# A change to a kernel

A Trainium2 kernel in raw Bass for eight cores. Each change is traced through the code before it is run; then its result is given, and at the end why.

## The inputs

From the reference program:

~~~python
kernel_name = 'mk_prb_d1_jaxref_2048_b23f8f'
def setup_inputs(seed: int = 0):
    np.random.seed(seed)
    _w = jnp.asarray
    def _L0_attn_setup():
        import jax, jax.numpy as jnp
        import numpy as np
        B, T, HID = (2, 2048, 2048)
        H, KV, D = (32, 8, 64)
        G = H // KV
        WINDOW = 256
        THETA = 10000.0
        def _rotate_half(u):
            u1, u2 = (u[..., :D // 2], u[..., D // 2:])
            return jnp.concatenate([-u2, u1], axis=-1)
        key = jax.random.key(seed)
        ks = jax.random.split(key, 10)
        s_in = 1.0 / np.sqrt(HID)
        s_o = 1.0 / np.sqrt(H * D)
        return {'x': jax.random.normal(ks[0], (B, T, HID), jnp.float32), 'Wq': jax.random.normal(ks[1], (HID, H * D), jnp.float32) * s_in, 'bq': jax.random.normal(ks[2], (H * D,), jnp.float32) * 0.01, 'Wk': jax.random.normal(ks[3], (HID, KV * D), jnp.float32) * s_in, 'bk': jax.random.normal(ks[4], (KV * D,), jnp.float32) * 0.01, 'Wv': jax.random.normal(ks[5], (HID, KV * D), jnp.float32) * s_in, 'bv': jax.random.normal(ks[6], (KV * D,), jnp.float32) * 0.01, 'Wo': jax.random.normal(ks[7], (H * D, HID), jnp.float32) * s_o, 'bo': jax.random.normal(ks[8], (HID,), jnp.float32) * 0.01, 'sinks': jax.random.normal(ks[9], (H,), jnp.float32) * 0.1}
    _L0_attn_in = _L0_attn_setup()
    def _L0_ffn_setup():
        import jax, jax.numpy as jnp
        import numpy as np
        EPS = 1e-05
        def _quant_weight(w):
            scale = jnp.mean(jnp.abs(w)) + EPS
            wq = jnp.clip(jnp.round(w / scale), -1.0, 1.0)
            return (wq, scale)
        def _quant_act(x):
            s = jnp.max(jnp.abs(x), axis=-1, keepdims=True) / 127.0 + EPS
            xq = jnp.clip(jnp.round(x / s), -128.0, 127.0)
            return (xq, s)
        def _qlinear(x, w):
            wq, ws = _quant_weight(w)
            xq, xs = _quant_act(x)
            y = jnp.einsum('bsi,oi->bso', xq, wq)
            return y * xs * ws
        key = jax.random.key(seed)
        k1, k2, k3, k4 = jax.random.split(key, 4)
        H, I = (2048, 8192)
        x = jax.random.normal(k1, (4, 4096, H), dtype=jnp.float32)
        w_gate = jax.random.normal(k2, (I, H), dtype=jnp.float32) * (1.0 / np.sqrt(H))
        w_up = jax.random.normal(k3, (I, H), dtype=jnp.float32) * (1.0 / np.sqrt(H))
        w_down = jax.random.normal(k4, (H, I), dtype=jnp.float32) * (1.0 / np.sqrt(I))
        return {'x': x, 'w_gate': w_gate, 'w_up': w_up, 'w_down': w_down}
    _L0_ffn_in = _L0_ffn_setup()
    _d = {
        "L0_attn_x": _L0_attn_in["x"],
        "L0_attn_Wq": _L0_attn_in["Wq"],
        "L0_attn_bq": _L0_attn_in["bq"],
        "L0_attn_Wk": _L0_attn_in["Wk"],
        "L0_attn_bk": _L0_attn_in["bk"],
        "L0_attn_Wv": _L0_attn_in["Wv"],
        "L0_attn_bv": _L0_attn_in["bv"],
        "L0_attn_Wo": _L0_attn_in["Wo"],
        "L0_attn_bo": _L0_attn_in["bo"],
        "L0_attn_sinks": _L0_attn_in["sinks"],
        "L0_ffn_w_gate": _L0_ffn_in["w_gate"],
        "L0_ffn_w_up": _L0_ffn_in["w_up"],
        "L0_ffn_w_down": _L0_ffn_in["w_down"],
    }
    _x0 = _d["L0_attn_x"]
    _d["L0_attn_x"] = jax.random.normal(jax.random.fold_in(jax.random.key(seed), 1), (8, 2048, 2048), dtype=_x0.dtype)
    del _x0
    return _d
~~~

## The kernel

This version passes the check below. Parts that the changes do not touch are left out, as marked.

~~~python
import numpy as np
import ml_dtypes
import concourse.bass as bass
import concourse.mybir as mybir
from concourse.bass_utils import run_bass_kernel_spmd
from contextlib import ExitStack
F32 = mybir.dt.float32
BF16 = mybir.dt.bfloat16
F8 = mybir.dt.float8e4
AX = mybir.AxisListType.X
AF = mybir.ActivationFunctionType
OP = mybir.AluOpType
# ... lines 13 to 41 left out
def build_nc(T):
# ... lines 43 to 49 left out
        return nc.dram_tensor(name, shape, dt, kind="ExternalInput").ap()
    def scrd(name, shape, dt):
        return nc.dram_tensor(name, shape, dt, kind="Internal").ap()
# ... lines 53 to 59 left out
    c.wg_d = din("wg_r", [32, 128, 4096]); c.wu_d = din("wu_r", [32, 128, 4096])
# ... lines 61 to 74 left out
    def gsb(name, shape, dt):
        return c.ges.enter_context(nc.sbuf_tensor(name, shape, dt))
    c.sem = lambda name: c.ges.enter_context(nc.semaphore(name))
    class DQ:
        def __init__(self, name, nslots):
            self.sems = [c.sem(f"{name}{i}") for i in range(nslots)]
            self.tot = [0] * nslots
        def inc(self, inst, slot=0):
            inst.then_inc(self.sems[slot], 16)
            self.tot[slot] += 16
            return (slot, self.tot[slot])
        def wait(self, eng, mark):
# ... lines 87 to 93 stand in the diff
    c.on1_t = gsb("on1_t", [1, 128], F32)
    c.bq_t = gsb("bq_t", [128, HDCN], F32)
    c.bk_t = gsb("bk_t", [128, 4], F32)
    c.dum = gsb("dum", [128, 8], F32)
    c.eps_t = gsb("eps_t", [128, 1], F32)
# ... lines 99 to 106 left out
def _attn(c):
    nc, blk, T, TCN = c.nc, c.blk, c.T, c.TCN
    cur = [(nc.sbuf_base + 31) // 32 * 32]
    def at(name, shape, dt, nbytes, off=None):
        if off is None:
            off = cur[0]
            cur[0] += (nbytes + 31) // 32 * 32
        return nc.alloc_sbuf_tensor_at(name, shape, dt, offset=off)
# ... lines 115 to 127 left out
    wst = [at(f"wst{i}", [128, 1024], F32, 4096) for i in range(2)]
    wH = [at(f"wH{i}", [128, 2048], BF16, 4096) for i in range(2)]
    wL = [at(f"wL{i}", [128, 2048], BF16, 4096) for i in range(2)]
# ... lines 131 to 152 left out
    oH = [at(f"oH{i}", [128, 512], BF16, 1024) for i in range(2)]
    oL = [at(f"oL{i}", [128, 512], BF16, 1024) for i in range(2)]
    kcH = at("kcH", [128, 1024], BF16, 2048)
# ... lines 156 to 162 stand in the diff
    es1.close()
    es = ExitStack()
    psm = lambda n, s, d=F32: es.enter_context(nc.psum_tensor(n, s, d))
    pS = [psm("pS0", [128, 1024]), psm("pS1", [128, 1024])]
    pP = psm("pP", [128, 1024])
# ... lines 168 to 174 stand in the diff
    t_lq = c.sem("t_lq"); s_lh = c.sem("s_lh"); s_lq = c.sem("s_lq")
    s_ll = c.sem("s_ll"); v_ll = c.sem("v_ll"); v_own = c.sem("v_own"); v_cst = c.sem("v_cst")
    s_wh = c.sem("s_wh"); v_wl = c.sem("v_wl")
# ... lines 178 to 184 left out
    v_z1 = c.sem("v_z1"); s_z1 = c.sem("s_z1")
    mk = {}
    NU = 256
    NG = 261
    G_PRE = (128, 129, 130)
    def unit_of(G):
        if 0 <= G < 128:
            return G
        if 131 <= G < 259:
            return G - 3
        return None
# ... lines 196 to 202 left out
        U = unit_of(G)
# ... lines 204 to 214 left out
    for h in range(2):
        for b in range(16):
            g = b // 4
            q = [(h, "Q", b + 1, 0), (h, "Q", b + 1, 1)]
            if b == 15:
                fill = ([(1, "K", 0, 0), (1, "K", 0, 1), (1, "Q", 0, 0)]
                        if h == 0 else [])
            elif g == 3:
                fill = q
            elif b % 4 == 0:
                fill = q + [(h, "K", g + 1, 0)]
            elif b % 4 == 1:
                fill = [q[0], (h, "K", g + 1, 1), q[1]]
            elif b % 4 == 2:
                fill = q + [(h, "V", g + 1, 0)]
            else:
                fill = [q[0], (h, "V", g + 1, 1), q[1]]
            if h == 0 and b == 0:
                fill = fill[2:]
# ... lines 234 to 245 left out
    end_g = {}
    for h in range(2):
        for b in range(16):
            n = len(bj[h, b])
            for i, j in enumerate(bj[h, b]):
                end_g[j] = g_of(h * 128 + b * 8) + (8 * (i + 1) + n - 1) // n - 1
    for i, j in enumerate(pre1):
        end_g[j] = G_PRE[i]
    jend = {}
    for j, G in end_g.items():
        jend.setdefault(G, []).append(j)
    wblk, wlast = [], {}
    for j, (h, kind, i, ch) in enumerate(jobs):
        if (h, kind, i) not in wlast:
            wblk.append((h, kind, i))
        wlast[h, kind, i] = j
    widx = {w: n for n, w in enumerate(wblk)}
# ... lines 263 to 269 stand in the diff
    def unit(U):
        h, r = U // 128, U % 128
# ... lines 272 to 277 stand in the diff
            if t >= 3:
                eng.wait_ge(v_xn, t - 2)
            mk["x", t] = qX.inc(eng.dma_start(
                out=xb[t % 3][:], in_=c.x_d[t * 128:(t + 1) * 128, :]), t % 3)
        for t in range(2):
            load_x(t)
        for dst, src in [(c.idb_t, c.idb_d), (c.idf_t, c.idf_d), (c.RT_t, c.RT_d),
# ... lines 285 to 292 stand in the diff
                mk["w", i] = qW.inc(eng.dma_start(
                    out=wst[i % 2][:],
                    in_=c.wqkv_d[w_src(n), :, hf * 1024:(hf + 1) * 1024]), i % 2)
        def load_trig(h, ch):
            qT.inc(eng.dma_start(out=cosT[:, ch * 512:(ch + 1) * 512],
                                 in_=c.cos_d[:, (2 * h + ch) * 512:
                                             (2 * h + ch + 1) * 512]), ch)
            mk["trig", h, ch] = qT.inc(eng.dma_start(
                out=sinT[:, ch * 512:(ch + 1) * 512],
                in_=c.sin_d[:, (2 * h + ch) * 512:(2 * h + ch + 1) * 512]), ch)
# ... lines 303 to 322 left out
        for ch in range(2):
            load_trig(0, ch)
        for t in range(TCN + 1):
# ... lines 326 to 333 left out
            if t in (2, 5, 10, 12, 14):
                load_w({2: 1, 5: 2, 10: 3, 12: 4, 14: 5}[t])
        for s in range(2):
# ... lines 337 to 356 stand in the diff
                    eng.wait_ge(t_job, j + 1)
                    for x, d in ((xnh, c.xnh_d), (xnl, c.xnl_d)):
                        mk["xr", ch] = qXr.inc(eng.dma_start(
                            out=x[:, ch * 8192:(ch + 1) * 8192], in_=d[ch]), ch)
            for j in jend.get(G - 3, []):
                h, kind, i, ch = jobs[j]
                if h == 0 and kind == "Q" and i == 15:
                    eng.wait_ge(v_r, j + 1)
                    load_trig(1, ch)
            U = unit_of(G - 2)
            if U is not None and U % 4 == 3:
# ... lines 368 to 371 left out
                for d, o in ((c.oh_d, oH), (c.ol_d, oL)):
                    mk["o", U // 4] = qO.inc(eng.dma_start(
# ... lines 374 to 386 stand in the diff
        def done(ins):
            nown[0] += 1
            ins.then_inc(v_own, 1)
# ... lines 390 to 395 stand in the diff
        def bn(t):
            st = lst[t % 4]
            qX.wait(eng, mk["x", t])
# ... lines 399 to 404 left out
        def ln(t):
# ... lines 406 to 411 left out
            eng.tensor_scalar(out=xn[t % 2][:], in0=xb[t % 3][:], scalar1=mv[:, 0:1],
                              scalar2=mv[:, 3:4], op0=OP.subtract,
                              op1=OP.mult).then_inc(v_xn, 1)
            eng.wait_ge(v_xn, t + 1)
            done(eng.tensor_reduce(out=mv[:, 4:5], in_=xn[t % 2][:], axis=AX, op=OP.max,
                                   apply_absolute_value=True))
# ... lines 418 to 423 left out
        def ln_q(t):
# ... lines 425 to 427 left out
            eng.tensor_scalar(out=xn[t % 2][:], in0=xn[t % 2][:],
                              scalar1=lmv[t % 4][:, 5:6], scalar2=C23, op0=OP.mult,
                              op1=OP.add).then_inc(v_xq, 1)
        def ln_out(t):
            s, tl = t // 4, t % 4
            if t >= 9:
                qNs.wait(eng, mk["ns", t - 1, 1])
# ... lines 435 to 437 left out
                    "p (e x) -> p e x", e=16)[:, 0:8, tl * 128:(tl + 1) * 128]
            else:
# ... lines 440 to 454 stand in the diff
                eng.wait_ge(t_job, j + 1)
                if j >= 2:
# ... lines 457 to 459 left out
                eng.tensor_tensor(out=rb[j % 2][:].rearrange("p (t x) -> p t x", t=4),
                                  in0=pf[j % 2][:].rearrange("p (t x) -> p t x", t=4),
                                  in1=bsl, op=OP.add).then_inc(v_r, 1)
# ... lines 463 to 467 left out
            qT.wait(eng, mk["trig", h, ch])
            if j >= 1:
                eng.wait_ge(v_r, j)
            eng.tensor_tensor(out=rt2[:], in0=pf[j % 2][:],
                              in1=sinT[:, ch * 512:(ch + 1) * 512],
                              op=OP.mult).then_inc(v_jf, 1)
            eng.wait_ge(v_jf, j + 1)
            eng.wait_ge(p_cos, k + 1)
            eng.tensor_tensor(out=rb[j % 2][:], in0=rb[j % 2][:], in1=rt2[:],
                              op=OP.add).then_inc(v_r, 1)
        def job_out(j):
            h, kind, i, ch = jobs[j]
            if kind == "Q":
                hi, lo = qH[i % 2], qL[i % 2]
            elif kind == "K":
                hi, lo = kH[i % 2], kL[i % 2]
            else:
                hi, lo = vH[i % 2], vL[i % 2]
            sl = slice(ch * 512, (ch + 1) * 512)
            eng.wait_ge(s_hi, j + 1)
            eng.tensor_tensor(out=lo[:, sl], in0=rb[j % 2][:], in1=hi[:, sl],
                              op=OP.subtract).then_inc(v_fin, 1)
        bn(0)
        bn(1)
        for t in range(TCN + 1):
            if t < TCN:
                ln(t)
# ... lines 495 to 501 stand in the diff
                job_out(t - 9)
            if t in (6, 8):
# ... lines 504 to 510 left out
        def p_lo(U):
# ... lines 512 to 514 left out
            eng.tensor_tensor(
# ... lines 516 to 518 left out
                op=OP.subtract).then_inc(v_pl, 1)
# ... lines 520 to 533 left out
        def recips(U):
            for hd in range(2):
                eng.wait_ge(s_ex, 2 * U + hd + 1)
                eng.reciprocal(out=smt[U % 2][:, 4 + hd:5 + hd],
                               in_=smt[U % 2][:, 2 + hd:3 + hd]).then_inc(v_rc, 1)
        def o_lo(U):
            k = (U // 4) % 2
            sl = slice((U % 4) * 128, (U % 4 + 1) * 128)
            eng.wait_ge(s_oh, U + 1)
            eng.tensor_tensor(out=oL[k][:, sl],
                              in0=pP[:, 0:128],
                              in1=oH[k][:, sl], op=OP.subtract).then_inc(v_ol, 1)
        for G in range(-1, NG):
            pu, ns = prev_u(G), next_s(G)
            if pu is not None:
# ... lines 549 to 572 stand in the diff
    @blk.scalar
    def _(eng):
        eng.wait_ge(v_cst, 1)
        def std(t):
            eng.wait_ge(v_bn, t + 1)
            eng.activation(out=lmv[t % 4][:, 2:3], in_=lmv[t % 4][:, 1:2], func=AF.Sqrt,
                           bias=c.eps_t[:], scale=1.0).then_inc(s_std, 1)
        def x_hi(t):
# ... lines 581 to 584 left out
            eng.activation(out=xhb[t % 2][:], in_=xn[t % 2][:], func=AF.Copy, bias=0.0,
                           scale=1.0).then_inc(s_xh, 1)
        def x_q(t):
# ... lines 588 to 590 left out
            eng.activation(out=xqb[:], in_=xn[t % 2][:], func=AF.Copy, bias=-C23,
                           scale=1.0).then_inc(s_xq, 1)
        def half_of(ap, e0):
            return ap.rearrange("p (e x) -> p e x", e=16)[:, e0:e0 + 8, :]
        def ln_hi(t):
            s, tl = t // 4, t % 4
            for i in range(2):
# ... lines 598 to 601 left out
                else:
                    if i == 0 and t >= 9:
                        qNs.wait(eng, mk["ns", t - 1, 0])
                    dst = half_of(sth[:], 8 * i)
                eng.activation(out=dst, in_=pln[i][:].rearrange("p (e x) -> p e x", e=8),
                               func=AF.Copy, bias=0.0, scale=1.0).then_inc(s_lh, 1)
        def ln_lo(t):
# ... lines 609 to 613 left out
            else:
                if t >= 9:
                    qNs.wait(eng, mk["ns", t - 1, 1])
                dst = half_of(stl[:], 8)
            eng.activation(out=dst, in_=pln[3][:].rearrange("p (e x) -> p e x", e=8),
                           func=AF.Copy, bias=0.0, scale=1.0).then_inc(s_ll, 1)
        def ln_xq(t):
            for i in range(2):
                eng.wait_ge(t_lq, 2 * t + i + 1)
                if i == 0 and t >= 2:
                    qXs.wait(eng, mk["xs", t - 2])
# ... lines 625 to 640 stand in the diff
                return
            k = qk_idx[j]
            bias = c.bq_t[:, i:i + 1] if kind == "Q" else c.bk_t[:, i:i + 1]
            eng.wait_ge(t_job, j + 1)
            if j >= 2 and j - 2 in qk_idx:
                eng.wait_ge(t_rt, qk_idx[j - 2] + 1)
                eng.wait_ge(p_cos, qk_idx[j - 2] + 1)
            eng.activation(out=qs[j % 2][:], in_=pf[j % 2][:], func=AF.Identity,
                           bias=bias, scale=1.0).then_inc(s_qs, 1)
        def job_hi(j):
            h, kind, i, ch = jobs[j]
            sl = slice(ch * 512, (ch + 1) * 512)
# ... lines 653 to 658 left out
            else:
                hi = (kH if kind == "K" else vH)[i % 2]
                if h == 0 and i == 1:
                    for r in range(2):
                        qNs.wait(eng, mk["ns", TCN - 1, r])
                n = 128 * h + 32 * (i - 1)
                if n > 0:
                    eng.wait_ge(t_s if kind == "K" else t_av, n)
                if h == 1 or i >= 2:
                    eng.wait_ge(p_car, min(i - 1, 4) if h == 0 else 4)
            eng.activation(out=hi[:, sl], in_=rb[j % 2][:], func=AF.Copy, bias=0.0,
                           scale=1.0).then_inc(s_hi, 1)
        std(0)
        std(1)
        for t in range(TCN + 1):
# ... lines 674 to 679 left out
                std(t + 2)
            if t < TCN:
                ln_hi(t)
# ... lines 683 to 689 stand in the diff
                job_hi(t - 8)
            if t in (5, 6):
                q_in(t - 5)
            if t >= 9 and t - 7 < NPRE:
                q_in(t - 7)
        def p_hi(U):
# ... lines 696 to 700 left out
            eng.activation(
                out=ptH[U % 2][:].rearrange("p (h x) -> p h x", h=2)[:, :, c0:384],
                in_=pP[:].rearrange("p (h x) -> p h x", h=2)[:, :, c0:384],
                func=AF.Copy, bias=0.0, scale=1.0).then_inc(s_ph, 1)
        def exps(U):
# ... lines 706 to 710 left out
            for hd in range(2):
                eng.activation(out=pb[U % 2][:, hd * 392 + c0:hd * 392 + 385],
                               in_=pS[U % 2][:, hd * 512 + c0:hd * 512 + 385],
                               func=AF.Exp, bias=smt[U % 2][:, hd:hd + 1], scale=1.0,
                               accum_out=smt[U % 2][:, 2 + hd:3 + hd]).then_inc(s_ex, 1)
        def o_hi(U):
            k = (U // 4) % 2
            eng.wait_ge(t_av, U + 1)
            if U >= 8 and U % 4 == 0:
                qO.wait(eng, mk["o", U // 4 - 2])
            eng.activation(out=oH[k][:, (U % 4) * 128:(U % 4 + 1) * 128],
                           in_=pP[:, 0:128],
                           func=AF.Copy, bias=0.0, scale=1.0).then_inc(s_oh, 1)
        for G in range(-1, NG):
# ... lines 725 to 749 stand in the diff
    def _(eng):
        def x_lo(t):
# ... lines 752 to 754 left out
            eng.tensor_tensor(out=xlb[t % 2][:], in0=xn[t % 2][:], in1=xhb[t % 2][:],
                              op=OP.subtract).then_inc(p_xl, 1)
        def cos_part(j):
            if j not in qk_idx:
                return
            h, kind, i, ch = jobs[j]
            eng.wait_ge(s_qs, qk_idx[j] + 1)
            if j >= 2:
                eng.wait_ge(s_hi, j - 1)
                eng.wait_ge(v_fin, j - 1)
            qT.wait(eng, mk["trig", h, ch])
            eng.tensor_tensor(out=rb[j % 2][:], in0=qs[j % 2][:],
                              in1=cosT[:, ch * 512:(ch + 1) * 512],
                              op=OP.mult).then_inc(p_cos, 1)
        def carry(j):
            h, kind, i, ch = jobs[j]
# ... lines 771 to 782 left out
        for t in range(TCN + 1):
            if t < TCN:
                x_lo(t)
            if t in (5, 6):
                cos_part(t - 5)
            if t >= 9 and t - 7 < NPRE:
                cos_part(t - 7)
        def norm(U):
            h, b, tl, t, nk = unit(U)
            c0 = (3 - nk) * 128
            for hd in range(2):
                sl = slice(hd * 392 + c0, hd * 392 + 384)
                eng.wait_ge(v_rc, 2 * U + hd + 1)
                eng.tensor_scalar(out=pb[U % 2][:, sl], in0=pb[U % 2][:, sl],
                                  scalar1=smt[U % 2][:, 4 + hd:5 + hd], scalar2=None,
# ... lines 798 to 807 stand in the diff
                for j in range(NPRE):
                    carry(j)
            for j in jend.get(G - 3, []):
# ... lines 811 to 813 left out
    def _(eng):
        qC.wait(eng, mk["consts"])
        def ln_tr(t, i, src, sem):
# ... lines 817 to 839 left out
        pend = []
        def rope(force=False):
            while pend and (force or pend[0][1] <= 0):
                j = pend.pop(0)[0]
                eng.wait_ge(s_qs, qk_idx[j] + 1)
                eng.matmul(pf[j % 2][:], c.RT_t[:], qs[j % 2][:], start=True,
                           stop=True).then_inc(t_rt, 1)
        def job_begin(j):
# ... lines 848 to 855 stand in the diff
                eng.wait_ge(s_lh, 8 * (ch + 1))
                eng.wait_ge(s_ll, 4 * (ch + 1))
                eng.wait_ge(v_ll, 4 * (ch + 1))
            if h == 1 and kind == "K":
                qXr.wait(eng, mk["xr", ch])
        def job_mm(j, k):
            h, kind, i, ch = jobs[j]
            wi = widx[h, kind, i] % 2
            if kind == "V":
                tl, r = k // 48, k % 48
                kt, ps = r // 3, r % 3
                w = (wL if ps == 1 else wH)[wi][:, kt * 128:(kt + 1) * 128]
                o = ch * 8192 + kt * 512 + tl * 128
                x = (xnl if ps == 2 else xnh)[:, o:o + 128]
# ... lines 870 to 875 stand in the diff
            return eng.matmul(pf[j % 2][:], w, x, start=(k == 0), stop=(k == 47))
        state = [0, 0]
        def fill(ticks, stop_at):
            while ticks > 0 and state[0] < stop_at:
                j = state[0]
                per = 1 if jobs[j][1] == "V" else 4
                tot = 192 // per
                if state[1] == 0:
                    job_begin(j)
                n = min(ticks // per, tot - state[1])
                for k in range(state[1], state[1] + n):
                    ins = job_mm(j, k)
                ticks -= n * per
                state[1] += n
                if state[1] == tot:
                    ins.then_inc(t_job, 1)
                    state[0], state[1] = j + 1, 0
                    for p in pend:
                        p[1] = 0
                    if j in qk_idx:
                        pend.append([j, 1])
            rope()
            for p in pend:
                p[1] -= 1
        def whole(j):
            for _ in range(4):
                fill(48, j + 1)
        for t in range(5):
            ln_t(t)
# ... lines 905 to 909 left out
        rope(True)
# ... lines 911 to 972 left out
        def avs(U):
            h, b, tl, t, nk = unit(U)
            g = b // 4
            eng.wait_ge(v_fin, jpos[h, "V", g, tl // 4] + 1)
            eng.wait_ge(v_pl, U + 1)
            for kc in range(3 - nk, 3):
                for ps in range(3):
                    for hd in range(2):
                        sl = tl - 2 + kc
# ... lines 982 to 995 left out
        for G in range(0, NG):
            pu, ns, U = prev_u(G), next_s(G), unit_of(G)
            if G in G_PRE:
                if pu is not None:
                    avs(pu)
                whole(pre1[G - G_PRE[0]])
                if ns is not None:
                    rope(True)
                    scores(ns)
                continue
            if ns is not None:
                scores(ns)
            n, stop_at = 0, 0
            if U is not None:
                own = bj[U // 128, (U % 128) // 8]
                if own:
                    n, stop_at = 8 * len(own), own[-1] + 1
            fill(n, stop_at)
            if pu is not None:
                avs(pu)
            fill(n, stop_at)
            if U is not None:
                transp(U)
            fill(n, stop_at)
        eng.wait_ge(s_oh, NU)
        eng.wait_ge(v_ol, NU)
        eng.transpose(pS[0][:, 0:128], c.idf_t[:], c.idf_t[:]).then_inc(c.phz, 1)
    es.close()
def _wo(c):
    nc, blk, T, TCN = c.nc, c.blk, c.T, c.TCN
    es = ExitStack()
    sb = lambda n, s, d: es.enter_context(nc.sbuf_tensor(n, s, d))
# ... lines 1028 to 1036 left out
    stg = [sb(f"stg{i}", [128, 2048], F32) for i in range(2)]
# ... lines 1038 to 1042 left out
    s_d = c.sem("s_d"); v_d = c.sem("v_d")
    mk = {}
# ... lines 1045 to 1082 left out
    def _(eng):
        eng.wait_ge(c.phz, PB)
        eng.wait_ge(v_wo, 16)
        for n in range(64):
            if n >= 2 and n % 2 == 0:
                eng.wait_ge(s_d, n // 2)
# ... lines 1089 to 1095 left out
    def _(eng):
        eng.wait_ge(c.phz, PB)
        q_b.wait(eng, mk["bo"])
# ... lines 1099 to 1102 left out
        for t in range(TCN):
            pp = p15[t % 2]
            q_o.wait(eng, mk["o", t])
# ... lines 1106 to 1125 left out
    def _(eng):
        eng.wait_ge(c.phz, PB)
        eng.wait_ge(t_bo, 1)
        eng.tensor_copy(out=bo_b[:], in_=p15[1][:]).then_inc(v_bo, 1)
        for i in range(16):
            eng.wait_ge(s_wo, i + 1)
            sl = slice(i * 2048, (i + 1) * 2048)
            eng.tensor_tensor(out=wol_s[:, sl], in0=stg[i % 2][:], in1=woh_s[:, sl],
                              op=OP.subtract).then_inc(v_wo, 1)
# ... lines 1135 to 1141 stand in the diff
            if t >= 2:
                q_y.wait(eng, mk["y", t - 2])
            eng.tensor_tensor(out=ty[t % 2][:], in0=p15[t % 2][:], in1=bo_b[:],
                              op=OP.add).then_inc(v_y0, 1)
            q_x.wait(eng, mk["x", t])
            eng.wait_ge(v_y0, t + 1)
            eng.tensor_tensor(out=ty[t % 2][:], in0=ty[t % 2][:], in1=xb15[:],
                              op=OP.add).then_inc(v_ty, 1)
        q_y.wait(eng, mk["y", TCN - 2])
        q_y.wait(eng, mk["y", TCN - 1])
        eng.memset(c.dum[:, 1:2], 0.0).then_inc(c.phz, 1)
    @blk.scalar
    def _(eng):
        eng.wait_ge(c.phz, PB)
        for i in range(16):
            q_w.wait(eng, mk["w", i])
            eng.activation(out=woh_s[:, i * 2048:(i + 1) * 2048], in_=stg[i % 2][:],
                           func=AF.Copy, bias=0.0, scale=1.0).then_inc(s_wo, 1)
        for n in range(0, 64, 2):
# ... lines 1161 to 1167 stand in the diff
def _ffn(c):
    nc, blk, T, TCN, SCN = c.nc, c.blk, c.T, c.TCN, c.SCN
    es = ExitStack()
# ... lines 1171 to 1177 left out
    def at(name, shape, dt, nbytes, off=None):
        if off is None:
            off = cur[0]
            cur[0] += (nbytes + 31) // 32 * 32
        return nc.alloc_sbuf_tensor_at(name, shape, dt, offset=off)
# ... lines 1183 to 1225 left out
    mk = {}
# ... lines 1227 to 1282 left out
    def _(eng):
        eng.wait_ge(c.phz, PB)
        def load(tile):
# ... lines 1286 to 1292 left out
            if tile[0] == "w":
                _, g, j = tile
                src = (c.wg_d, c.wu_d)[j % 2][g, :, (j // 2) * 1024:(j // 2 + 1) * 1024]
            elif tile[0] == "d":
                cb, kt = tile[1] // 32, 2 * (tile[1] % 32)
                src = c.wd_d[cb, :, kt * 512:(kt + 2) * 512]
            else:
                _, t, p = tile
                if t % 4 == 0 and p == 0:
                    for i in range(4):
                        q_zs.wait(eng, mk[("z", UL + t + i)])
                src = c.zt_d[t, :, p * 1024:(p + 1) * 1024]
# ... lines 1305 to 1329 left out
        for k in range(NK):
# ... lines 1331 to 1333 left out
            else:
                q_zs.wait(eng, mk[("z", NU - 4 + k)])
# ... lines 1336 to 1352 left out
        q_yo.wait(eng, mk[("o", NK - 2)])
        q_yo.wait(eng, mk[("o", NK - 1)])
    @blk.vector
    def _(eng):
# ... lines 1357 to 1366 left out
        done(eng.tensor_reduce(out=smf[:, 0:3],
                               in_=c.wsum[:].rearrange("p (m x) -> p m x", m=3),
                               axis=AX, op=OP.add))
        self_wait()
        eng.tensor_copy(out=smf[:, 12:13], in_=smf[:, 0:1]).then_inc(v_sc, 1)
        eng.wait_ge(t_sc, 1)
        done(eng.tensor_scalar(out=smf[:, 3:6], in0=pT[:, 0:3],
                               scalar1=float(2.0 ** -24), scalar2=1e-5,
                               op0=OP.mult, op1=OP.add))
        self_wait()
        done(eng.reciprocal(out=smf[:, 6:9], in_=smf[:, 3:6]))
        done(eng.tensor_scalar(out=xsu[:], in0=c.xs_all[:], scalar1=smf[:, 4:5],
                               scalar2=None, op0=OP.mult))
        self_wait()
        done(eng.reciprocal(out=epsz[:], in_=xsu[:]))
        done(eng.tensor_scalar(out=xssw[:], in0=xsu[:], scalar1=smf[:, 5:6],
                               scalar2=None, op0=OP.mult))
        self_wait()
        done(eng.tensor_scalar(out=epsz[:], in0=epsz[:], scalar1=1e-5, scalar2=None,
                               op0=OP.mult))
        self_wait()
        eng.tensor_copy(out=smf[:, 13:14], in_=epsz[:, 0:1]).then_inc(v_sc, 1)
        def quant(tile):
            n = pos[tile]
            col = 8 if tile[0] == "d" else 6 + tile[2] % 2
            q_it.wait(eng, mk[tile])
            eng.tensor_scalar(out=ring[n % 4][:], in0=ring[n % 4][:],
                              scalar1=smf[:, col:col + 1], scalar2=C23,
                              op0=OP.mult, op1=OP.add).then_inc(v_ts, 1)
        def zquant(tile):
            n = pos[tile]
            _, t, p = tile
            q_it.wait(eng, mk[tile])
            sl = mB[:, t * 128:(t + 1) * 128].unsqueeze(1).broadcast_to([128, 8, 128])
            r3 = ring[n % 4][:].rearrange("p (k x) -> p k x", k=8)
            eng.tensor_tensor(out=r3, in0=r3, in1=sl, op=OP.mult).then_inc(v_zt, 1)
# ... lines 1403 to 1409 left out
            eng.tensor_scalar(out=zqT[t % 2][:, p * 1024:(p + 1) * 1024],
                              in0=ring[n % 4][:], scalar1=C23, scalar2=C23,
                              op0=OP.add, op1=OP.subtract).then_inc(v_zq, 1)
# ... lines 1413 to 1430 left out
        def gate(u):
            g, s, b = unit(u)
            eng.wait_ge(t_u, u + 1)
            if u >= 4:
                eng.wait_ge(v_m, u - 3)
                q_zs.wait(eng, mk[("z", u - 4)])
            eng.tensor_tensor(out=za[u % 4][:], in0=pu6[2 * (u % 3)][:],
                              in1=xsB[:, s * 512:(s + 1) * 512],
                              op=OP.mult).then_inc(v_g, 1)
        def zmul(u):
            eng.wait_ge(s_si, u + 1)
            eng.tensor_tensor(out=za[u % 4][:], in0=za[u % 4][:],
                              in1=pu6[2 * (u % 3) + 1][:],
                              op=OP.mult).then_inc(v_z, 1)
# ... lines 1445 to 1452 left out
        def row_scale(s):
            cs = slice(4 * s, 4 * s + 4)
            eng.wait_ge(t_rm, s + 1)
            done(eng.tensor_reduce(out=smf[:, 9:13],
                                   in_=pT[:].rearrange("p (j x) -> p j x", j=4),
                                   axis=AX, op=OP.max))
# ... lines 1459 to 1494 left out
        def yout(k):
            t, cb = grp(k)
            eng.wait_ge(t_k, k + 1)
            q_yl.wait(eng, mk[("y", k)])
# ... lines 1499 to 1518 left out
    def _(eng):
        eng.wait_ge(c.phz, PB)
        eng.wait_ge(v_sc, 2)
        def sign(tile):
# ... lines 1523 to 1538 left out
            eng.activation(out=dst, in_=ring[n % 4][:], func=AF.Sign, bias=nC23[:],
                           scale=1.0, saturate=False).then_inc(s_sg, 1)
        def zabs(u):
            eng.wait_ge(v_z, u + 1)
            eng.activation(out=pu6[2 * (u % 3)][:], in_=za[u % 4][:], func=AF.Abs,
                           bias=0.0, scale=1.0).then_inc(s_ab, 1)
        for j in range(8):
            sign(("w", 0, j))
        for u in range(NU):
# ... lines 1548 to 1551 left out
            eng.activation(out=za[u % 4][:], in_=za[u % 4][:], func=AF.Silu, bias=0.0,
                           scale=smf[:, 3:4]).then_inc(s_si, 1)
# ... lines 1554 to 1701 left out
~~~

## The check

Each version is built for the chip and then run in the instruction-level simulator with its race detector on. The run must end, and the outputs must be finite and agree with the reference within bounds. A version can fail by a data race, a semaphore race, a deadlock, NaN or inf, wrong values, a read of memory that it has not written, or a refusal by the build. The simulator fills memory that was never written with NaN and refuses most reads of bytes that still belong to an earlier tile.

## Change 1, to the kernel above

~~~diff
--- before.py
+++ after.py
@@ -87,7 +87,7 @@
             eng.wait_ge(self.sems[mark[0]], mark[1])
     c.DQ = DQ
     c.xs_all = gsb("xs_all", [128, c.TCN], F32)
-    c.wsum = gsb("wsum", [128, 192], F32)
+    c.wsum = gsb("wsum", [128, 384], F32)
     c.idb_t = gsb("idb_t", [128, 128], BF16)
     c.idf_t = gsb("idf_t", [128, 128], F32)
     c.RT_t = gsb("RT_t", [128, 128], F32)
@@ -156,7 +156,7 @@
     kcL = at("kcL", [128, 1024], BF16, 2048)
     vcH = at("vcH", [128, 1024], BF16, 2048)
     vcL = at("vcL", [128, 1024], BF16, 2048)
-    wsb = [at(f"wsb{i}", [128, 2048], F32, 8192) for i in range(2)]
+    wsb = [at(f"wsb{i}", [128, 1024], F32, 4096) for i in range(4)]
     es1 = ExitStack()
     pln = [es1.enter_context(nc.psum_tensor(f"pln{i}", [128, 1024], BF16))
            for i in range(6)]
@@ -168,7 +168,7 @@
     pf = [psm("pfq0", [128, 512]), psm("pfq1", [128, 512])]
     qC = c.DQ("qC", 1); qX = c.DQ("qX", 3); qW = c.DQ("qW", 2)
     qXs = c.DQ("qXs", 2); qNs = c.DQ("qNs", 2); qXr = c.DQ("qXr", 2)
-    qT = c.DQ("qT", 2); qO = c.DQ("qOs", 2); qZ = c.DQ("qZ", 2)
+    qT = c.DQ("qT", 2); qO = c.DQ("qOs", 2); qZ = c.DQ("qZ", 4)
     v_bn = c.sem("v_bn"); s_std = c.sem("s_std"); v_xn = c.sem("v_xn")
     s_xh = c.sem("s_xh"); p_xl = c.sem("p_xl"); v_xq = c.sem("v_xq")
     s_xq = c.sem("s_xq"); t_lh = c.sem("t_lh"); t_ll = c.sem("t_ll")
@@ -263,7 +263,10 @@
     NW = len(wblk)
     wsplit = {}
     for n in range(6, NW):
-        wsplit.setdefault(end_g[wlast[wblk[n - 2]]] + 1, []).append(n)
+        G0 = end_g[wlast[wblk[n - 2]]]
+        dense = any(g in G_PRE for g in range(G0 - 1, G0 + 5))
+        for hf in range(2):
+            wsplit.setdefault(G0 + (1 if dense else 2 + hf), []).append((n, hf))
     def w_src(n):
         h, kind, i = wblk[n]
         return i if kind == "Q" else (16 + i if kind == "K" else 20 + i)
@@ -272,6 +275,11 @@
         b, tl = r // 8, r % 8
         t = 8 * h + tl
         return h, b, tl, t, min(t, 2) + 1
+    NZ = 256
+    Z_AT = (1, 2, 2, 4, 5, 5, 7, 7)
+    zunit = {}
+    for n in range(NZ):
+        zunit.setdefault(n // 8 * 8 + Z_AT[n % 8], []).append(n)
     @blk.sync
     def _(eng):
         def load_x(t):
@@ -285,8 +293,8 @@
                          (c.on1_t, c.on1_d), (c.bq_t, c.bq_d), (c.bk_t, c.bk_d),
                          (snk, c.sinks_d), (bvB, c.bv_d), (mask2, c.mask_d)]:
             mk["consts"] = qC.inc(eng.dma_start(out=dst[:], in_=src), 0)
-        def load_w(n):
-            for hf in range(2):
+        def load_w(n, halves=(0, 1)):
+            for hf in halves:
                 i = 2 * n + hf
                 if i >= 2:
                     eng.wait_ge(v_wl, i - 1)
@@ -337,20 +345,16 @@
             qXs.wait(eng, mk["xs", TCN - 2 + s])
             qNs.wait(eng, mk["ns", TCN - 1, s])
         def load_z(n):
-            if n >= 2:
-                m = n - 2
-                if m % 2 == 0:
-                    eng.wait_ge(s_z1, m // 2 + 1)
-                else:
-                    eng.wait_ge(v_z1, m // 2 + 1)
-            src = (c.wg_d, c.wu_d)[n // 64][(n % 64) // 2, :,
-                                            (n % 2) * 2048:(n % 2 + 1) * 2048]
-            mk["z", n] = qZ.inc(eng.dma_start(out=wsb[n % 2][:], in_=src), n % 2)
+            if n >= 4:
+                eng.wait_ge((s_z1, v_z1)[n % 2], (n - 4) // 2 + 1)
+            src = (c.wg_d, c.wu_d)[n // 128][(n % 128) // 4, :,
+                                             (n % 4) * 1024:(n % 4 + 1) * 1024]
+            mk["z", n] = qZ.inc(eng.dma_start(out=wsb[n % 4][:], in_=src), n % 4)
         load_w(6)
         for G in range(0, NG):
-            for n in wsplit.get(G - 1, []):
+            for n, hf in wsplit.get(G - 1, []):
                 if n + 1 < NW:
-                    load_w(n + 1)
+                    load_w(n + 1, (hf,))
             for j in jend.get(G - 1, []):
                 h, kind, i, ch = jobs[j]
                 if h == 0 and kind == "Q" and i == 15:
@@ -374,13 +378,14 @@
                         out=d.transpose([1, 0, 2])[:, t - 3:t + 1,
                                                    b * 128:(b + 1) * 128],
                         in_=o[k][:].rearrange("p (t x) -> p t x", t=4)), k)
+            if G == 0:
+                for n in range(3):
+                    load_z(n)
             U = unit_of(G)
-            if U is not None and U >= 128:
-                if U == 128:
-                    load_z(0)
-                    load_z(1)
-                elif U - 128 + 1 < 128:
-                    load_z(U - 128 + 1)
+            if U is not None:
+                for n in zunit.get(U, []):
+                    if n + 3 < NZ:
+                        load_z(n + 3)
     @blk.vector
     def _(eng):
         nown = [0]
@@ -390,6 +395,7 @@
         def own():
             eng.wait_ge(v_own, nown[0])
         eng.memset(c.eps_t[:], 1e-5)
+        eng.memset(c.wsum[:, 320:384], 0.0)
         qC.wait(eng, mk["consts"])
         eng.tensor_scalar(out=c.bq_t[:], in0=c.bq_t[:], scalar1=0.125, scalar2=None,
                           op0=OP.mult).then_inc(v_cst, 1)
@@ -440,15 +446,14 @@
                 dst = stl[:].rearrange("p (e x) -> p e x", e=16)[:, 0:8, :]
             eng.tensor_copy(out=dst, in_=pln[2][:].rearrange(
                 "p (e x) -> p e x", e=8)).then_inc(v_ll, 1)
-        def w_lo(n):
-            for hf in range(2):
-                i = 2 * n + hf
-                sc = 0.125 if wblk[n][1] == "Q" else 1.0
-                sl = slice(hf * 1024, (hf + 1) * 1024)
-                eng.wait_ge(s_wh, i + 1)
-                eng.scalar_tensor_tensor(out=wL[n % 2][:, sl], in0=wst[i % 2][:],
-                                         scalar=sc, in1=wH[n % 2][:, sl], op0=OP.mult,
-                                         op1=OP.subtract, reverse1=False).then_inc(v_wl, 1)
+        def w_lo(n, hf):
+            i = 2 * n + hf
+            sc = 0.125 if wblk[n][1] == "Q" else 1.0
+            sl = slice(hf * 1024, (hf + 1) * 1024)
+            eng.wait_ge(s_wh, i + 1)
+            eng.scalar_tensor_tensor(out=wL[n % 2][:, sl], in0=wst[i % 2][:],
+                                     scalar=sc, in1=wH[n % 2][:, sl], op0=OP.mult,
+                                     op1=OP.subtract, reverse1=False).then_inc(v_wl, 1)
         def rot(j):
             h, kind, i, ch = jobs[j]
             if kind == "V":
@@ -495,7 +500,8 @@
             if 1 <= t <= TCN:
                 ln_out(t - 1)
             if t in (2, 4, 10, 12, 14, 16):
-                w_lo({2: 0, 4: 1, 10: 2, 12: 3, 14: 4, 16: 5}[t])
+                for hf in range(2):
+                    w_lo({2: 0, 4: 1, 10: 2, 12: 3, 14: 4, 16: 5}[t], hf)
             if t in (7, 9):
                 job_out((t - 7) // 2)
             if t >= 11 and t - 9 < NPRE:
@@ -549,24 +555,25 @@
                 p_lo(pu)
             if ns is not None and G not in G_PRE:
                 row_max(ns)
-                recips(ns)
             if pu is not None:
                 o_lo(pu)
+            if ns is not None and G not in G_PRE:
+                recips(ns)
+            for j in jend.get(G - 2, []):
+                job_out(j)
             for j in jend.get(G - 1, []):
                 rot(j)
-            for j in jend.get(G - 2, []):
-                job_out(j)
-            for n in wsplit.get(G, []):
-                w_lo(n)
+            for n, hf in wsplit.get(G, []):
+                w_lo(n, hf)
             if ns is not None and G in G_PRE:
                 row_max(ns)
                 recips(ns)
-            U = unit_of(G)
-            if U is not None and U >= 128 and U % 2 == 1:
-                n = U - 128
-                qZ.wait(eng, mk["z", n])
-                eng.tensor_reduce(out=c.wsum[:, n:n + 1], in_=wsb[n % 2][:], axis=AX,
-                                  op=OP.add, apply_absolute_value=True).then_inc(v_z1, 1)
+            for n in zunit.get(unit_of(G), []):
+                if n % 2 == 1:
+                    qZ.wait(eng, mk["z", n])
+                    eng.tensor_reduce(out=c.wsum[:, n:n + 1], in_=wsb[n % 4][:], axis=AX,
+                                      op=OP.add,
+                                      apply_absolute_value=True).then_inc(v_z1, 1)
         for k in range(2):
             qO.wait(eng, mk["o", NU // 4 - 2 + k])
         eng.memset(c.dum[:, 1:2], 0.0).then_inc(c.phz, 1)
@@ -625,16 +632,15 @@
                 eng.activation(out=half_of(stx[t % 2][:], 8 * i),
                                in_=pln[4 + i][:].rearrange("p (e x) -> p e x", e=8),
                                func=AF.Copy, bias=0.0, scale=1.0).then_inc(s_lq, 1)
-        def w_hi(n):
+        def w_hi(n, hf):
             if n >= 2:
                 eng.wait_ge(t_job, wlast[wblk[n - 2]] + 1)
-            for hf in range(2):
-                i = 2 * n + hf
-                sc = 0.125 if wblk[n][1] == "Q" else 1.0
-                qW.wait(eng, mk["w", i])
-                eng.activation(out=wH[n % 2][:, hf * 1024:(hf + 1) * 1024],
-                               in_=wst[i % 2][:], func=AF.Copy, bias=0.0,
-                               scale=sc).then_inc(s_wh, 1)
+            i = 2 * n + hf
+            sc = 0.125 if wblk[n][1] == "Q" else 1.0
+            qW.wait(eng, mk["w", i])
+            eng.activation(out=wH[n % 2][:, hf * 1024:(hf + 1) * 1024],
+                           in_=wst[i % 2][:], func=AF.Copy, bias=0.0,
+                           scale=sc).then_inc(s_wh, 1)
         def q_in(j):
             h, kind, i, ch = jobs[j]
             if kind == "V":
@@ -683,7 +689,8 @@
             if 1 <= t <= TCN:
                 ln_xq(t - 1)
             if t in (1, 3, 9, 11, 13, 15):
-                w_hi({1: 0, 3: 1, 9: 2, 11: 3, 13: 4, 15: 5}[t])
+                for hf in range(2):
+                    w_hi({1: 0, 3: 1, 9: 2, 11: 3, 13: 4, 15: 5}[t], hf)
             if t in (6, 8):
                 job_hi((t - 6) // 2)
             if t >= 10 and t - 8 < NPRE:
@@ -725,25 +732,24 @@
             pu, ns = prev_u(G), next_s(G)
             if pu is not None:
                 p_hi(pu)
+            for j in jend.get(G - 1, []):
+                q_in(j)
+            if pu is not None:
+                o_hi(pu)
             if ns is not None and G not in G_PRE:
                 exps(ns)
-            if pu is not None:
-                o_hi(pu)
-            for j in jend.get(G, []):
-                q_in(j)
-            for j in jend.get(G - 1, []):
+            for j in jend.get(G - 2, []):
                 job_hi(j)
-            for n in wsplit.get(G, []):
-                w_hi(n)
+            for n, hf in wsplit.get(G, []):
+                w_hi(n, hf)
             if ns is not None and G in G_PRE:
                 exps(ns)
-            U = unit_of(G)
-            if U is not None and U >= 128 and U % 2 == 0:
-                n = U - 128
-                qZ.wait(eng, mk["z", n])
-                eng.activation(out=wsb[n % 2][:], in_=wsb[n % 2][:], func=AF.Abs,
-                               bias=0.0, scale=1.0,
-                               accum_out=c.wsum[:, n:n + 1]).then_inc(s_z1, 1)
+            for n in zunit.get(unit_of(G), []):
+                if n % 2 == 0:
+                    qZ.wait(eng, mk["z", n])
+                    eng.activation(out=wsb[n % 4][:], in_=wsb[n % 4][:], func=AF.Abs,
+                                   bias=0.0, scale=1.0,
+                                   accum_out=c.wsum[:, n:n + 1]).then_inc(s_z1, 1)
         eng.activation(out=c.dum[:, 0:1], in_=c.eps_t[:], func=AF.Copy, bias=0.0,
                        scale=0.0).then_inc(c.phz, 1)
     @blk.gpsimd
@@ -798,10 +804,10 @@
                                   op0=OP.mult).then_inc(p_nm, 1)
         for G in range(-1, NG):
             ns = next_s(G)
+            for j in jend.get(G - 1, []):
+                cos_part(j)
             if ns is not None and G not in G_PRE:
                 norm(ns)
-            for j in jend.get(G, []):
-                cos_part(j)
             if ns is not None and G in G_PRE:
                 norm(ns)
             if G == 0:
@@ -848,8 +854,9 @@
             h, kind, i, ch = jobs[j]
             n = widx[h, kind, i]
             if ch == 0:
-                eng.wait_ge(s_wh, 2 * n + 2)
-                eng.wait_ge(v_wl, 2 * n + 2)
+                both = 2 if kind == "V" else 1
+                eng.wait_ge(s_wh, 2 * n + both)
+                eng.wait_ge(v_wl, 2 * n + both)
             if j >= 2:
                 eng.wait_ge(v_jf, j - 1)
             if h == 0 and j < 4:
@@ -870,6 +877,10 @@
                 return eng.matmul(pf[j % 2][:, tl * 128:(tl + 1) * 128], x, w,
                                   start=(r == 0), stop=(r == 47))
             kt, ps = k // 3, k % 3
+            if ch == 0 and k == 24:
+                n = widx[h, kind, i]
+                eng.wait_ge(s_wh, 2 * n + 2)
+                eng.wait_ge(v_wl, 2 * n + 2)
             w = (wL if ps == 2 else wH)[wi][:, kt * 128:(kt + 1) * 128]
             o = ch * 8192 + kt * 512
             x = (xnl if ps == 1 else xnh)[:, o:o + 512]
@@ -1135,7 +1146,7 @@
         for t in range(TCN):
             for n in (4 * t + 1, 4 * t + 3):
                 q_d.wait(eng, mk["d", n])
-                eng.tensor_reduce(out=c.wsum[:, 128 + n:129 + n], in_=stg[n % 2][:],
+                eng.tensor_reduce(out=c.wsum[:, 256 + n:257 + n], in_=stg[n % 2][:],
                                   axis=AX, op=OP.add,
                                   apply_absolute_value=True).then_inc(v_d, 1)
             eng.wait_ge(t_y, t + 1)
@@ -1161,7 +1172,7 @@
             q_d.wait(eng, mk["d", n])
             eng.activation(out=stg[n % 2][:], in_=stg[n % 2][:], func=AF.Abs, bias=0.0,
                            scale=1.0,
-                           accum_out=c.wsum[:, 128 + n:129 + n]).then_inc(s_d, 1)
+                           accum_out=c.wsum[:, 256 + n:257 + n]).then_inc(s_d, 1)
         eng.activation(out=c.dum[:, 0:1], in_=c.eps_t[:], func=AF.Copy, bias=0.0,
                        scale=0.0).then_inc(c.phz, 1)
     es.close()
~~~

### Trace

1. Hunks in order.
 - `wsum` goes from 192 to 384 columns.
 - `wsb` goes from two 8192-byte slots to four of 4096; `qZ` goes from 2 to 4 slots.
 - `wsplit` now holds `(n, hf)` pairs at `G0+1`, or `G0+2+hf`.
 - `NZ`, `Z_AT`, `zunit` are new; `load_w` takes halves; `load_z` is rewritten and runs from G=0.
 - Vector: memset of `wsum[:, 320:384]`, `w_lo(n, hf)`, `recips` after `o_lo`, `job_out` before `rot`, new reduce loop.
 - Scalar: `w_hi(n, hf)`; `q_in` moves from `jend[G]` to `jend[G-1]`, right after `p_hi`; `job_hi` moves from `jend[G-1]` to `jend[G-2]`; `o_hi` before `exps`; new Abs loop.
 - GpSimd: `cos_part` moves from `jend[G]` to `jend[G-1]`.
 - Tensor: `job_begin` waits for one weight half, with the second wait at `k == 24`.
 - `_wo`: accumulation columns become `256 + n`.

2. `wsum` columns. gate n=0..127, up n=128..255, down 256..319, zeros 320..383. `rearrange("p (m x) -> p m x", m=3)` gives x=128: gate, up, and down plus 64 zeros. All 384 columns are written. The memset precedes the `qC.wait` and the many later `v_own` waits on the same engine, and `_ffn` reads only after its phase. The columns are right.

3. `wsb` and `load_z`. 4×4096 equals 2×8192, so the space is unchanged. n=4 waits `s_z1 >= 1` (n=0 is even, scalar); n=5 waits `v_z1 >= 1`; n=255 waits `v_z1 >= (251)//2+1 = 126`, and n=251 is the 126th odd one. Source for n=255: `wu_d[31, :, 3072:4096]`. In bounds. Each slot has its own semaphore.

4. Z schedule. Unit 1 has n=0, unit 2 has n=1,2, unit 4 has n=3, and so on; load n+3 is issued when n's unit is reached. Load 4 at unit 1 waits for n=0, consumed in the same unit. The sync queue stalls there, but n=0 was loaded at G=0, so this closes by itself.

5. Weight halves. A Q or K job of ch 0 uses `kt = k//3`; k=24 gives kt=8, column 1024, the start of half 1. So the wait `2*n+2` at `k == 24` precedes the first use of half 1. V uses both halves per tl and waits for 2. This closes.

6. Question: with `q_in` a G later, can tensor still reach what scalar waits for first? Tensor's `rope` does `eng.wait_ge(s_qs, qk_idx[j] + 1)`, and `s_qs` comes only from `q_in`. A finished job is appended as `[j, 1]`; that fill's own `rope()` skips it, then `p[1] -= 1` makes it 0, so the very next `fill` call emits the wait.

7. Where a job ends within a G. Tensor's order is `scores(ns)`, fill, `avs(pu)`, fill, `transp(U)`, fill. With one or two own jobs, n=8 or 16 per fill, and 192 ticks finish in a third fill. The rope then falls in the first fill of G+1, after `transp(U)` of G.

8. With three own jobs n=24: a job takes 8 fills. Job 0 ends in fill 8, the second fill of the third unit; its rope is in the third fill, after `transp(U)`. Job 1 ends in fill 16, the first fill of the sixth unit, as `end_g = g_of(...) + (16 + 2)//3 - 1 = +5` agrees. Its rope is in the second fill of that same unit, before `transp(U)`.

9. Does such a middle job occur with a Q or K kind? The printed list for `b % 4 == 1` is `[q[0], (h, "K", g + 1, 1), q[1]]`, so h=0, b=1 has a K in the middle; b=4 has a Q. How `bj` is filled from `fill` is left out, but the `end_g` and `8 * len(own)` formulas fit these lists. For b=1 the job ends at G=13.

10. Scalar at that point. In the old order q_in ran at iteration 13, after `p_hi(pu)`, `exps(ns)` and `o_hi(pu)`; these need only earlier transposes, `scores(ns)` and `avs(pu)`, all before tensor's second fill. In the new order iteration 14 begins with `p_hi(pu)`, then `q_in` for `jend[13]`.

11. Which unit is pu at 14? `prev_u`'s body is left out, so it is tested by the buffer. `p_hi` reads `pP`, and there is only one `pP`, which `avs` also uses (`o_hi` reads `pP[:, 0:128]`). Were pu two units back, the next unit's transposes would already have overwritten it. So pu at G=14 is unit 13, whose transposes come from `transp(13)` at tensor's G=13. `p_hi`'s wait lines are left out, but it cannot read those transposes without waiting for them.

12. Close the cycle. Tensor, G=13, second fill: waits `s_qs` for job j. Scalar issues that `q_in(j)` at iteration 14, behind `p_hi(13)`. `p_hi(13)` waits for `transp(13)`. `transp(13)` stands in tensor's program after the blocked rope matmul. The Trainium skill's tensor engine page says matmuls start and complete in program order, only weight loads being pulled ahead, and its PSUM page calls the ScalarE queue strict FIFO; neither can step around the other. No timing avoids it.

13. Remaining places. `job_hi` at jend+2 comes after `rot` at jend+1, and vector's `job_out` at jend+2 waits on it; `rot` waits for `p_cos`, issued at GpSimd's jend+1. None of these breaks the cycle, since `s_qs` has no other source. `c.wsum` and `_wo` agree.

14. Weighing: the columns, slots and half waits hold. The order of rope against the delayed `q_in` forms a cycle at the first block with three jobs, certain on every schedule if `bj` follows the printed lists. The forecast is a hang early in attention, around G=13.

Verdict before the run: it deadlocks (chance of passing: 8 in 100).

### Result

The version deadlocked.

~~~text
DeadlockException: Deadlock detected!
simulate(): machine quiescent with 5 timeline(s) still parked — deadlock:
  Core 0: PE waits for ACT, ACT waits for PE.
  Core 0: PE is stuck at I-13188 (EventSemaphore, just before kernel.py:851): s_qs (Sem140) is 8 and must be >= 9. ACT I-6135 (Activation, kernel.py:654) would add 1, but comes 6 instructions after I-6129, where ACT is stuck; 71 more instructions would add to it.
  Core 0: ACT is stuck at I-6129 (EventSemaphore, just before kernel.py:708): t_t (Sem153) is 13 and must be >= 14. PE I-13199 (Matmult, kernel.py:979) would add 1, but comes 11 instructions after I-13188, where PE is stuck; 242 more instructions would add to it.
  Core 0: DVE is stuck at I-1872 (EventSemaphore, just before kernel.py:521): s_ph (Sem154) is 13 and must be >= 14. ACT I-6131 (Activation, kernel.py:708) would add 1, but comes 2 instructions after I-6129, where ACT is stuck; 242 more instructions would add to it.
  Core 0: PL is stuck at I-9570 (EventSemaphore, just after kernel.py:802): s_qs (Sem140) is 8 and must be >= 9. ACT I-6135 (Activation, kernel.py:654) would add 1, but comes 6 instructions after I-6129, where ACT is stuck; 71 more instructions would add to it.
  Core 0: SP is stuck at I-306 (EventSemaphore, just before kernel.py:352): s_z1 (Sem160) is 7 and must be >= 8. ACT I-6159 (Activation, kernel.py:750) would add 1, but comes 30 instructions after I-6129, where ACT is stuck; 120 more instructions would add to it.
~~~

## Trying a fix

Steps 8 to 12 found it: PE waits for `s_qs` 9 (it is 8), while ACT waits in `p_hi` for `t_t` 14, raised after PE's blocked rope. Only the second fill can emit this rope before `transp(U)`, so only that fill should hold it back.

~~~diff
--- before.py
+++ after.py
@@ -887,5 +887,5 @@
             return eng.matmul(pf[j % 2][:], w, x, start=(k == 0), stop=(k == 47))
         state = [0, 0]
-        def fill(ticks, stop_at):
+        def fill(ticks, stop_at, emit=True):
             while ticks > 0 and state[0] < stop_at:
                 j = state[0]
@@ -906,5 +906,6 @@
                     if j in qk_idx:
                         pend.append([j, 1])
-            rope()
+            if emit:
+                rope()
             for p in pend:
                 p[1] -= 1
@@ -1025,5 +1026,5 @@
             if pu is not None:
                 avs(pu)
-            fill(n, stop_at)
+            fill(n, stop_at, False)
             if U is not None:
                 transp(U)
~~~

A middle job's rope now falls in the third fill, after `transp(U)`, so `p_hi` and then `q_in` can finish. Ropes of jobs that end in the second or third fill, and those of the prelude, keep their places. The next job of the same `pf` slot starts well after the rope. No space or count changes. What remains is the join at `G_PRE`, where the kinds in `pre1` are left out, and races that the hang hid. Chance of passing: 80 in 100.

The patched version passed the check.

The pass confirms that the cycle is gone and that it hid no second fault the check can see, the join at `G_PRE` included; the patched version was not run on a chip. The patch cures the fault: the rope now stands after `transp(U)` in PE's program. Given up is the middle job's earlier rope, which now comes one fill later. By the printed order, moving `q_in` ahead of `p_hi` on ScalarE would break this cycle too; that was not run.

## Why change 1 failed

The rule that decides the case is cyclic order on two in-order engines, read from the code: a matmul and a ScalarE instruction each stood behind a wait that only the other engine's later instruction could end. Before the change, `q_in` in iteration `G` of the job's end stood ahead of `p_hi` for the unit of `G`, which runs in iteration `G + 1`, so a rope in the second fill was safe. By the order rules that step 12 takes from the skill pages, a chip would hang too (not run).

The trace in hindsight. The forecast was right, and by the real cause. Step 12 decided it, resting on the fill count in step 8.

Step 4 is false where it says "Load 4 at unit 1 waits for n=0". Unit 1 issues load 3, which has no wait, since `if n >= 4` guards it; load 4 is issued at unit 2, so no stall is placed at unit 1.

Step 9 inferred `bj` from left-out lines, and step 11 inferred `pu` and the wait of `p_hi`; the deadlock message bears out both. The patched version supports the same reading: it moves only ropes that the second fill would emit, and it passes.

To carry over. When a producer is moved behind another wait on its in-order engine, find each consumer's issue point on the other engine, counting the fills of every job list length, and check that the consumer does not precede the instruction which the new wait needs.
